# A change to a kernel

A Trainium2 kernel in raw Bass. Each change is traced through the code before it is run; then its result is given, and at the end why.

## The inputs

The reference program's inputs, by name, type and shape:

~~~text
x: float32 [32, 32, 128]
ctx_1024: float32 [32, 257, 128]
mask_1x1xSxS2_ik1: int32 [1, 1, 32, 257]
L0_xattn_Wq: float32 [128, 128]
L0_xattn_Wk: float32 [128, 128]
L0_xattn_Wv: float32 [128, 128]
L0_xattn_Wo: float32 [128, 128]
L0_xattn_bo: float32 [128]
L0_attn_q1_w: float32 [128, 128]
L0_attn_q1_b: float32 [128]
L0_attn_k1_w: float32 [128, 128]
L0_attn_k1_b: float32 [128]
L0_attn_k2_w: float32 [128, 128]
L0_attn_k2_b: float32 [128]
L0_attn_gw_w: float32 [8, 1]
L0_attn_gw_b: float32 [1]
L0_attn_sw_w: float32 [8, 1]
L0_attn_sw_b: float32 [1]
L0_attn_cp_w: float32 [128, 128]
L0_attn_cp_b: float32 [128]
L0_ffn_router_w: float32 [16, 128]
L0_ffn_bias: float32 [16]
L0_ffn_gate_w: float32 [16, 128, 128]
L0_ffn_up_w: float32 [16, 128, 128]
L0_ffn_down_w: float32 [16, 128, 128]
L0_ffn_sh_gate_w: float32 [128, 256]
L0_ffn_sh_up_w: float32 [128, 256]
L0_ffn_sh_down_w: float32 [256, 128]
L1_xattn_wq: float32 [128, 128]
L1_xattn_bq: float32 [128]
L1_xattn_wk: float32 [128, 128]
L1_xattn_bk: float32 [128]
L1_xattn_wv: float32 [128, 128]
L1_xattn_bv: float32 [128]
L1_xattn_wo: float32 [128, 128]
L1_xattn_bo: float32 [128]
L1_xattn_wnq: float32 [8, 8]
L1_xattn_bnq: float32 [8]
L1_xattn_wnk: float32 [8, 8]
L1_xattn_bnk: float32 [8]
L1_xattn_temperature: float32 [16, 1, 1]
L1_xattn_gamma: float32 [128]
L1_attn_w_qkv: float32 [384, 128]
L1_attn_w_proj: float32 [128, 128]
L1_attn_b_proj: float32 [128]
L1_attn_w_dwc: float32 [128, 3]
L1_attn_b_dwc: float32 [128]
L1_ffn_Wq: float32 [128, 128]
L1_ffn_routers: float32 [255, 128]
L1_ffn_leaf_keys: float32 [256, 128]
L1_ffn_leaf_values: float32 [256, 128]
L1_ffn_Wout_w: float32 [128, 128]
L1_ffn_Wout_b: float32 [128]
L2_attn_Wq: float32 [128, 128]
L2_attn_Wk: float32 [128, 128]
L2_attn_Wv: float32 [128, 128]
L2_attn_Wo: float32 [128, 128]
L2_attn_lambda_q1: float32 [8]
L2_attn_lambda_k1: float32 [8]
L2_attn_lambda_q2: float32 [8]
L2_attn_lambda_k2: float32 [8]
L2_ffn_Wg: float32 [128, 16]
L2_ffn_w1: float32 [16, 128, 512]
L2_ffn_w2: float32 [16, 512, 128]
L3_xattn_Wq: float32 [128, 128]
L3_xattn_b_q: float32 [128]
L3_xattn_Wk: float32 [128, 128]
L3_xattn_b_k: float32 [128]
L3_xattn_Wv: float32 [128, 128]
L3_xattn_b_v: float32 [128]
L3_xattn_Wo: float32 [128, 128]
L3_xattn_b_o: float32 [128]
L3_attn_Wk: float32 [128, 128]
L3_attn_Wq: float32 [128, 128]
L3_attn_Wv: float32 [128, 128]
L3_attn_Wo: float32 [128, 128]
L3_attn_bo: float32 [128]
L3_attn_kln_w: float32 [8]
L3_attn_kln_b: float32 [8]
L3_attn_qln_w: float32 [8]
L3_attn_qln_b: float32 [8]
L3_ffn_gate_w: float32 [128, 8]
L3_ffn_gate_b: float32 [8]
L3_ffn_w1: float32 [8, 128, 512]
L3_ffn_b1: float32 [8, 512]
L3_ffn_w2: float32 [8, 512, 128]
L3_ffn_b2: float32 [8, 128]
L3_ffn_ws1: float32 [128, 512]
L3_ffn_bs1: float32 [512]
L3_ffn_ws2: float32 [512, 128]
L3_ffn_bs2: float32 [128]
~~~

## The kernel

This version passes the check below. Parts that the changes do not touch are left out, as marked.

~~~python
from contextlib import ExitStack
import numpy as np
import concourse.bass as bass
from concourse import mybir
F32 = mybir.dt.float32
BF16 = mybir.dt.bfloat16
I32 = mybir.dt.int32
ALU = mybir.AluOpType
ACT = mybir.ActivationFunctionType
AX = mybir.AxisListType
P = 128
B, Q = 32, 32
T = B * Q
KEYS = 257
NT = T // P
HB = 512
HALVES = (0, 1)
HD = 8
LN_EPS = 1e-5
SHAPE_SCALE = float(1.0 / np.sqrt(np.float32(HD)))
# ... lines 21 to 23 left out
GROUPS = {"mean": P, "head_mean": HD, "pair_mean": 2 * HD}
# ... lines 25 to 36 left out
WIDX = {n: i for i, n in enumerate([w for w, _ in WEIGHTS] + MORE_WEIGHTS)}
VECTORS = [
    "L0_xattn_bo", "L0_attn_q1_b", "L0_attn_k1_b", "L0_attn_k2_b", "L0_attn_cp_b",
    "L0_attn_gw_w", "L0_attn_gw_b", "L0_attn_sw_w", "L0_attn_sw_b",
    "L1_xattn_bq", "L1_xattn_bk", "L1_xattn_bv", "L1_xattn_bo", "L1_xattn_bnq", "L1_xattn_bnk",
    "L1_xattn_temperature", "L1_xattn_gamma", "L1_attn_b_proj", "L1_attn_b_dwc",
    "L1_ffn_Wout_b", "L3_xattn_b_q", "L3_xattn_b_k", "L3_xattn_b_v", "L3_xattn_b_o",
    "L3_attn_bo", "L3_attn_kln_w", "L3_attn_kln_b", "L3_attn_qln_w", "L3_attn_qln_b", "L3_ffn_bs2",
]
VIDX = {n: i for i, n in enumerate(VECTORS)}
def rope_tables():
    inv_freq = (1.0 / np.float32(10000.0) ** (np.arange(0, HD, 2, dtype=np.float32) / HD)).astype(np.float32)
    pos = np.arange(Q, dtype=np.float32)
    freqs = np.repeat(pos[:, None] * inv_freq[None, :], 2, axis=-1).astype(np.float32)
    sv = ((np.arange(0, HD, 2, dtype=np.float32) + np.float32(0.4 * HD)) / np.float32(1.4 * HD)).astype(np.float32)
    power = ((pos - Q // 2) / np.float32(512.0)).astype(np.float32)
    scale = (sv[None, :] ** power[:, None]).astype(np.float32)
    scale = np.concatenate([scale, scale], axis=-1)
# ... lines 55 to 60 stand in the diff
    head, col = p // HD, c // HD
    rot = np.zeros((P, P), np.float32)
    for i in range(0, P, 2):
        rot[i + 1, i] = -1.0
# ... lines 65 to 70 stand in the diff
        "in_four": (p % 32) // HD == c // 32,
        "causal_cap": np.where(q32 <= p % 32, BIG, -BIG),
        "causal_keep": (p % 32) <= q32,
        "q_of": p % 32 == q32,
        "own_head": p // 32 == (c % 32) // HD,
        "batch_of": p // 32 == np.arange(4)[None, :],
        "ones": np.ones((P, P)),
        "same_head": head == col,
        "same_batch": p // 32 == c // 32,
        "own_eight": (p % 32) // HD == q32 // HD,
        "head_mean": (head == col) / HD,
        "pair_mean": (p // 16 == c // 16) / 16.0,
        "in_two": (p % 32) // 16 == np.arange(64)[None, :] // 32,
        "rot": rot,
        "rope": np.concatenate(rope, axis=1),
        "until_row": (p // 32 == c // 32) & (p <= c),
        "key_back": np.broadcast_to(np.arange(KEYS)[None, :] - 512.0, (P, KEYS)),
        "slot_iota": np.broadcast_to(np.arange(T)[None, :], (P, T)),
        "slot_of": p + P * np.arange(NT)[None, :],
        "until": p <= c,
        "before16": np.broadcast_to((np.arange(16)[None, :] < np.arange(16)[:, None]).reshape(1, 256), (P, 256)),
        "rest16": np.broadcast_to(15.0 - np.arange(16)[None, :], (P, 16)),
        "in_eight": (p % 64) // HD == np.arange(256)[None, :] // 32,
        "side": np.where(p % 64 >= 32, p % 32 // 12, -1) == np.arange(2)[None, :],
# ... lines 95 to 100 stand in the diff
def part_selectors(n):
    r = np.arange(3 * n)[None, :, None] % n == np.arange(n)[:, None, None]
    return np.ascontiguousarray(np.broadcast_to(r, (n, 3 * n, P))).astype(mybir.dt.np(BF16))
CONST_COLS = {}
_at = 0
for _name, _block in constant_blocks().items():
    CONST_COLS[_name] = (_at, _block.shape[1])
    _at += _block.shape[1]
CONST_WIDTH = _at
EARLY = CONST_COLS["ones"][0]
FAMILIES = {
    "q_projected": [(n, 2) for n in ("l0x_q", "l0a_q", "l1x_qa", "l1f_q", "l2a_q", "l3x_q", "l3a_q")],
    "k_projected": [(n, 2) for n in ("l0x_k", "l0a_k", "l2a_k", "l3a_k")],
    "v_projected": [(n, 2) for n in ("l2a_v")],
    "v_copied": [(n, 2) for n in ("l1a_vc", "l2a_vc")],
    "q_copied": [(n, 2) for n in ("l0x_qc", "l1f_qc", "l2a_qc", "l2f_xl", "l3a_qc")],
    "k_copied": [(n, 3 if n == "l2f_xp" else 2) for n in ("l0x_kc", "l2a_kc", "l2f_xp", "l3a_kc")],
# ... lines 118 to 159 left out
    "group_multiplied": [("l1a_w", 2), ("l2f_y", 8)],
    "group_taken": [("l1a_m", 2)],
    "counts_ready": [("l1a_num", 2), ("l2f_pre", 1)],
    "gates_multiplied": [("l1f_g", 4), ("l2f_row", 2)],
    "tokens_placed": [("l1f_lp", 1), ("l2f_disp", 8)],
    "tokens_mixed": [("l1f_r", 2), ("l2f_out", 2)],
    "operands_spread": [("l0a_wide", 4)],
    "second_scores": [("l0b_scores", 4), ("l2x_s", 8)],
    "second_masked": [("l0b_masked", 8), ("l2x_hit", 8)],
    "second_kept": [("l0b_pt", 4), ("l2x_sim", 8)],
    "second_outputs": [("l0b_o", 4), ("l2x_pv", 8)],
    "second_taken": [("l0b_o_read", 4), ("l2x_x", 8)],
    "second_values": [("l0b_vs", 4), ("l2x_hc", 8)],
    "ctx_c0": [("l1x_c0", 64), ("l2x_c0", 64), ("l2f_v0", 32), ("l3x_c0", 64)],
    "ctx_c1": [("l1x_c1", 64), ("l2x_c1", 64), ("l2f_v1", 32), ("l3x_c1", 64)],
    "ctx_c2": [("l1x_c2", 64), ("l2x_c2", 64), ("l2f_v2", 32), ("l3x_c2", 64)],
    "ctx_c3": [("l1x_c3", 64), ("l2x_c3", 64), ("l2f_v3", 32), ("l3x_c3", 64)],
# ... lines 177 to 183 stand in the diff
    _n = 0
    for _name, _count in _members:
        FAMILY[_name] = (_family, _n)
        _n += _count
def build(nc, io):
    ctx = ExitStack()
    with ctx:
        def sb(name, shape, dt=F32):
            return ctx.enter_context(nc.sbuf_tensor(name, shape, dt))
        sems = {}
        def sem(name):
            name = FAMILY.get(name, (name, 0))[0]
            if name not in sems:
                sems[name] = ctx.enter_context(nc.semaphore(name))
            return sems[name]
        def since(name, n):
            return n + FAMILY.get(name, (name, 0))[1]
        ps = ctx.enter_context(nc.psum_tensor("ps", [P, 8, HB], F32))
# ... lines 202 to 206 left out
        SCRATCH = sb("SCRATCH", [P, 6, T])
        A0, A1, A2, A3, A4, A5 = (SCRATCH[:, i, :] for i in range(6))
        TOK = sb("TOK", [P, NT, P])
        CT32 = sb("CT32", [P, B, Q])
        SHARED = sb("SHARED", [P, 12416])
        def part_of_shared(at, pattern, **sizes):
            n = int(np.prod(list(sizes.values())))
            return SHARED[:, at:at + n].rearrange(pattern, **sizes)
        MASKED = part_of_shared(0, "p (b c) -> p b c", b=B, c=P)
        SM = part_of_shared(4096, "p (r h k) -> p r h k", r=2, h=32, k=Q)
        PR = part_of_shared(6144, "p (r h k) -> p r h k", r=2, h=32, k=Q)
        PT = part_of_shared(8192, "p (r c) -> p r c", r=2, c=2 * HB)
        OM = part_of_shared(10240, "p (r c) -> p r c", r=2, c=2 * HB)
        KALL = part_of_shared(0, "p (b k) -> p b k", b=B, k=KEYS)
        QB = part_of_shared(B * KEYS, "p (b c) -> p b c", b=16, c=2 * P)
        DIFF = sb("DIFF", [P, 2, 16, Q])
        ST = sb("ST", [P, 4, 64])
        def cst(name):
            a, n = CONST_COLS[name]
            return CST[:, a:a + n]
# ... lines 227 to 230 left out
        def half(x, h):
            return x[:, h * HB:(h + 1) * HB]
        def tile4(x, t):
            return x[:, t * P:(t + 1) * P].rearrange("p (b q) -> p b q", b=4)
        def over(x, axis, n):
            y = x.unsqueeze(axis)
            shape = list(y.shape)
            shape[axis] = n
            return y.broadcast_to(shape)
# ... lines 240 to 244 left out
        LASTT = sb("LASTT", [P, B])
        MBIAS = sb("MBIAS", [P, KEYS], BF16)
        SELQ = sb("SELQ", [P, 2 * P], BF16)
        MASKI = sb("MASKI", [P, KEYS], I32)
        INVT = sb("INVT", [P, 1])
        HEADS = sb("HEADS", [P, 2, P])
        PX = sb("PX", [P, 2, 4, KEYS])
# ... lines 252 to 258 left out
        def by_columns(pe, out, lhs, rhs):
            for c in range(0, P, 32):
                m = pe.matmul(out[c:c + 32], lhs[:, c:c + 32], rhs, start=True, stop=True)
# ... lines 262 to 281 left out
        def inverse_scalar(act, name, n, mat, bank, eps):
            for h in HALVES:
                act.wait_ge(sem(name + "_var"), since(name + "_var", 2 * n + h + 1))
                w4 = 4 * P // GROUPS[mat]
                act.activation(ROOT[:, h, 0:w4], ps[:, bank + h, 0:w4], ACT.Sqrt, bias=eps).then_inc(sem(name + "_sd"), 1)
# ... lines 287 to 302 left out
        def norm_scalar(act, name, n, xc, sq, mat, eps, bank=0, between=None):
# ... lines 304 to 310 left out
            inverse_scalar(act, name, n, mat, bank + 2, eps)
            if between:
                between(1)
        def norm_vector(dve, name, n, src, xc, sq, mat, out, out_ready, bank=0, between=None):
            for h in HALVES:
                dve.wait_ge(sem(name + "_mean"), since(name + "_mean", 2 * n + h + 1))
                dve.tensor_tensor(half(xc, h), half(src, h), ps[:, bank + h, :], ALU.subtract).then_inc(sem(name + "_xc"), 1)
# ... lines 318 to 322 left out
            for h in HALVES:
                dve.wait_ge(sem(name + "_spread"), since(name + "_spread", 2 * n + h + 1))
                dve.tensor_tensor(half(out, h), half(xc, h), ps[:, bank + h, :], ALU.mult).then_inc(sem(out_ready), 1)
# ... lines 326 to 341 left out
        def spread(pool, name, src, ready, base=0, out=MASKED):
            for t in range(NT):
                if t % 4 == 0:
                    pool.wait_ge(sem(ready), since(ready, base + t // 4 + 1))
                pool.tensor_tensor(out[:, 4 * t:4 * t + 4, :].rearrange("p b (h q) -> p b h q", h=4),
                                   over(tile4(src, t), 2, 4),
                                   over(cst("in_four").rearrange("p (h q) -> p h q", h=4), 1, 4),
# ... lines 349 to 380 left out
        def block_take(dve, name, out, u, width=P):
            n = width // Q
            dve.wait_ge(sem(name + "_o"), since(name + "_o", u + 1))
            own = cst("in_four" if n == 4 else "in_two")
# ... lines 385 to 395 left out
        def block_softmax_vector(dve, name, out):
            for u in range(PAIRS + 2):
# ... lines 398 to 409 left out
                if 1 <= u <= PAIRS:
# ... lines 411 to 422 left out
                    if name == "l2a":
                        two = pr.rearrange("p (h j) k -> p h j k", j=2)
                        diff = DIFF[:, n % 2]
                        dve.scalar_tensor_tensor(out=diff, in0=two[:, :, 1], scalar=NEG_LAMBDA[:], in1=two[:, :, 0],
# ... lines 427 to 440 left out
        VBD = part_of_shared(4096, "p (b c) -> p b c", b=B, c=P)
        SMH = part_of_shared(8192, "p (r c) -> p r c", r=2, c=2 * HB)
        PTH = part_of_shared(10240, "p (r c) -> p r c", r=2, c=2 * HB)
        def heads_values_tensor(pe, bank, src, weight, u):
            own = weight.rearrange("p (g h d) -> p h g d", g=4, h=4)
            for b in range(8):
                n = 8 * u + b
                for h in range(4):
                    m = pe.matmul(ps[32 * h:32 * h + 32, bank, b * Q:(b + 1) * Q], src[:, n * Q:(n + 1) * Q], own[:, h],
                                  start=True, stop=True)
            return m
        def heads_values_scalar(act, out, bank):
            for h in range(4):
                m = act.activation(out.rearrange("p b (g h d) -> p h (b g) d", g=4, d=HD)[:, h],
                                   ps[:, bank, 0:2 * P].rearrange("p (c d) -> p c d", d=HD),
                                   ACT.Copy, scale=cst("batch_of")[:, h:h + 1])
            return m
        def heads_products(pe, masked, other, u, after=None):
            if after is not None:
                for g in range(4):
                    pe.matmul(ps[:, g, 0:2 * P], SELQ[32 * g:32 * g + 32, 0:P], over(after[32 * g:32 * g + 32, :], 1, 8),
                              start=True, stop=False, skip_group_check=True)
            for b in range(8):
                n = 8 * u + b
                for g in range(4):
                    m = pe.matmul(ps[:, g, b * Q:(b + 1) * Q], masked[32 * g:32 * g + 32, n, :],
                                  other[32 * g:32 * g + 32, n * Q:(n + 1) * Q], start=(after is None), stop=True,
                                  skip_group_check=True)
            return m
        def heads_outputs(pe, bank, values, pt):
            for b in range(8):
                for g in range(4):
                    m = pe.matmul(ps[32 * g:32 * g + 32, bank, b * Q:(b + 1) * Q], values[:, b, 32 * g:32 * g + 32],
                                  pt[:, (8 * g + b) * Q:(8 * g + b + 1) * Q], start=True, stop=True)
            return m
        def heads_sums(pe, bank, pt):
            for g in range(4):
                m = pe.matmul(ps[32 * g:32 * g + 32, bank, 2 * P:4 * P], cst("own_head")[:, 0:32], pt[:, g * 2 * P:(g + 1) * 2 * P],
# ... lines 479 to 529 left out
        def l0x_tensor(pe):
# ... lines 531 to 551 left out
            for h in HALVES:
                pe.wait_ge(sem("l0x_y"), since("l0x_y", 2 * h + 2))
                pe.matmul(ps[:, h, :], w("L0_xattn_Wo"), half(A5, h), start=True, stop=True).then_inc(sem("l0x_out"), 1)
        def l0x_scalar(act):
# ... lines 556 to 564 left out
            for h in HALVES:
                act.wait_ge(sem("l0x_q"), since("l0x_q", h + 1))
                act.activation(half(A4, h), ps[:, 6 + h, :], ACT.Copy, scale=SHAPE_SCALE).then_inc(sem("l0x_qc"), 1)
            heads_scalar(act, "l0x", vtile)
        def l0x_vector(dve):
# ... lines 570 to 572 left out
            ln_vector(dve, 0)
            dve.wait_ge(sem("ld_small"), since("ld_small", 16 * SMALL_LOADS))
            dve.tensor_tensor(HEADS[:, 0, :], WNQ[:], cst("same_head"), ALU.mult)
            dve.tensor_tensor(HEADS[:, 1, :], WNK[:], cst("same_head"), ALU.mult)
            dve.drain().then_inc(sem("heads_masked"), 1)
            dve.reciprocal(INVT[:], vec("L1_xattn_temperature"))
            dve.wait_ge(sem("heads_folded"), since("heads_folded", 1))
            dve.tensor_copy(WNQ[:], ps[:, 5, 0:P])
            dve.tensor_copy(WNK[:], ps[:, 5, P:2 * P])
            dve.tensor_tensor(BN[:, 0:1], ps[:, 5, 2 * P:2 * P + 1], vec("L1_xattn_bnq"), ALU.add)
            dve.tensor_tensor(BN[:, 1:2], ps[:, 5, 2 * P + 1:2 * P + 2], vec("L1_xattn_bnk"), ALU.add)
            heads_vector(dve, "l0x", A5)
            add_to_residual(dve, "l0x_out", (0, 1), vec("L0_xattn_bo"))
        def l0x_gpsimd(pool):
            pool.wait_ge(sem("ld_cst"), since("ld_cst", 32))
            spread(pool, "l0x", A4, "l0x_qc")
        SQD = float(np.sqrt(np.float32(HD)))
# ... lines 590 to 596 stand in the diff
        PTXB = sb("PTXB", [P, 8 * KEYS])
        MASKEDB = part_of_turns(4096, "p (b c) -> p b c", b=B, c=P)
        VBDB = part_of_shared(8192, "p (r b c) -> p r b c", r=2, b=8, c=P)
        PTB = PTXB[:, 0:4 * HB].rearrange("p (r c) -> p r c", r=2)
        RT = sb("RT", [P, 12, P])
        def half_tok(x, h):
            return x[:, 4 * h:4 * h + 4, :].rearrange("p t c -> p (t c)")
        def l0a_tensor(pe):
            def vtile(u):
                if u >= 2:
                    pe.wait_ge(sem("l0a_vs"), since("l0a_vs", u - 1))
                heads_values_tensor(pe, 4 + u % 2, XN, cst("ident"), u).then_inc(sem("l0a_hv"), 1)
            def gates(x, weight, bank, some):
                for t in some:
                    m = by_columns(pe, ps[:, bank, 16 * t:16 * t + 16], x[:, t * P:(t + 1) * P], weight)
                return m
            ln_tensor(pe, 1)
# ... lines 614 to 630 left out
            for h in HALVES:
                for i, x, bank in ((1, A2, 2), (2, TOK[:].rearrange("p t c -> p (t c)"), 0)):
                    pe.wait_ge(sem("l0a_wide"), since("l0a_wide", 2 * h + i))
                    for t in range(4 * h, 4 * h + 4):
                        m = pe.transpose(ps[:, bank + h, t % 4 * P:(t % 4 + 1) * P], x[:, t * P:(t + 1) * P], cst("ident"))
# ... lines 636 to 639 left out
            for u in range(PAIRS + 2):
# ... lines 641 to 652 left out
                if u < PAIRS:
# ... lines 654 to 657 left out
                    heads_products(pe, MASKEDB, A4, u).then_inc(sem("l0b_scores"), 1)
# ... lines 659 to 673 left out
            for h in HALVES:
                pe.wait_ge(sem("l0a_yy"), since("l0a_yy", h + 1))
                pe.matmul(ps[:, h, :], w("L0_attn_cp_w"), half(A5, h), start=True, stop=True).then_inc(sem("l0a_out"), 1)
        def l0a_scalar(act):
# ... lines 678 to 684 left out
            for h in HALVES:
                act.wait_ge(sem("l0a_k2"), since("l0a_k2", h + 1))
                act.activation(half(A5, h), ps[:, h, :], ACT.Sigmoid, bias=K2B[:], scale=K2_SCALE).then_inc(sem("l0a_k2s"), 1)
# ... lines 688 to 701 left out
        def l0a_vector(dve):
            head16 = cst("same_head").rearrange("p (k g) -> p k g", g=HD)[:, :, 0]
# ... lines 704 to 721 left out
            for h in HALVES:
                dve.tensor_scalar(half(A4, h), half(A0, h), 1.0 / SQD, None, ALU.mult)
# ... lines 724 to 728 left out
            def wide(x):
                return x.rearrange("p (c d) -> p c d", d=HD)
            for h in HALVES:
                c = slice(64 * h, 64 * h + 64)
                dve.tensor_tensor(wide(half(A2, h)), over(RT[:, 4, c], 2, HD), over(RT[:, 1, c], 2, HD),
                                  ALU.mult).then_inc(sem("l0a_wide"), 1)
                dve.tensor_copy(wide(half_tok(TOK, h)), over(RT[:, 3, c], 2, HD)).then_inc(sem("l0a_wide"), 1)
# ... lines 736 to 740 left out
            for h in HALVES:
                dve.scalar_tensor_tensor(out=half(A4, h), in0=half(A4, h), scalar=0.02, in1=half(A4, h), op0=ALU.mult,
# ... lines 743 to 755 left out
            for u in range(PAIRS + 2):
# ... lines 757 to 768 left out
                if u >= 2:
                    n = u - 2
                    c = slice(2 * n * P, (2 * n + 2) * P)
                    dve.tensor_copy(batches(A5[:, c])[:, :, 0:1], batches(A2[:, c])[:, :, 0:1])
                    dve.wait_ge(sem("l0b_o"), since("l0b_o", n + 1))
                    dve.tensor_tensor(batches(A5[:, c])[:, :, 1:Q], batches(A2[:, c])[:, :, 1:Q],
# ... lines 775 to 779 left out
        def l0a_gpsimd(pool):
            spread(pool, "l0b", A5, "l0a_k2s", 0, MASKEDB)
# ... lines 782 to 784 left out
        EW = part_of_turns(0, "p (e a n) -> p e a n", e=E0, a=3, n=P)
# ... lines 786 to 822 left out
        def route_tensor(pe, weight, n, bank=0, tiles=range(NT)):
            for t in tiles:
                m = by_columns(pe, ps[:, bank, t * n:(t + 1) * n], XN[:, t * P:(t + 1) * P], weight)
            return m
        def turn_parts_tensor(pe, rows, name, bank=0):
            pe.wait_ge(sem(name + "_parts"), since(name + "_parts", 1))
            for t in range(NT):
                m = pe.matmul(ps[0:rows, bank + t // 4, (t % 4) * P:(t % 4 + 1) * P], PARTS[:, t, 0:rows], IDB[:], start=True, stop=True)
                if t % 4 == 3:
                    m.then_inc(sem(name + "_turned"), 1)
        def turn_parts_scalar(act, rows, name, bank=0):
            for h in HALVES:
                act.wait_ge(sem(name + "_turned"), since(name + "_turned", h + 1))
                act.copy(half(COMBT, h)[0:rows], ps[0:rows, bank + h, :]).then_inc(sem(name + "_combt"), 1)
        LEAD = 6
        def l0f_tensor(pe):
# ... lines 839 to 861 left out
            def down(e):
                for h in HALVES:
# ... lines 864 to 867 left out
                    pe.matmul(ps[:, 6 + h, :], EW[:, e, 2, :], half(UNIT[:, e % UNITS], h), start=(e == 0), stop=(e == E0 - 1),
                              skip_group_check=True).then_inc(sem("l0f_down"), 1)
# ... lines 870 to 980 left out
                for h in HALVES:
                    pool.wait_ge(sem("l0f_silu"), since("l0f_silu", 2 * e + h + 1))
                    pool.wait_ge(sem("l0f_upc"), since("l0f_upc", 2 * e + h + 1))
                    if e >= UNITS:
                        pool.wait_ge(sem("l0f_down"), since("l0f_down", 2 * (e - UNITS) + h + 1))
                    pool.tensor_tensor(half(UNIT[:, e % UNITS], h), half(SILU[:, e % 2], h), half(UP[:, e % 2], h),
                                       ALU.mult).then_inc(sem("l0f_unit"), 1)
        def l0f_sync(sp):
            def experts(k, a, b):
                sp.dma_start(EW[:, a:b].rearrange("p e a n -> p e (a n)"),
                             io["l0f_w"][a:b].rearrange("e p c -> p e c")).then_inc(sem("l0f_w%d" % k), 16)
            sp.wait_ge(sem("x_ready"), since("x_ready", 4))
            experts(0, 0, 2)
            experts(1, 2, 10)
            sp.dma_start(SEL, io["l0f_sel"].rearrange("e p c -> p e c")).then_inc(sem("l0f_sel"), 16)
            sp.wait_ge(sem("l0b_o"), since("l0b_o", PAIRS))
            experts(2, 10, E0)
# ... lines 998 to 1004 stand in the diff
        OUTS = PX[:].rearrange("p r g k -> p (r g k)")[:, 0:2 * HB].rearrange("p (r c) -> p r c", r=2)
        SUMS = PX[:].rearrange("p r g k -> p (r g k)")[:, 2 * HB:3 * HB].rearrange("p (r c) -> p r c", r=2)
        QUADS = sb("QUADS", [P, 2, 4, P], BF16)
        ROWS = sb("ROWS", [P, 8, P], BF16)
        MAXP = sb("MAXP", [P, 2, P], BF16)
        MAXR = sb("MAXR", [P, 2, 2 * P], BF16)
        NEGP = sb("NEGP", [P, 3, P], BF16)
        LEFTQ = sb("LEFTQ", [P, 16])
        MASKL = sb("MASKL", [Q, P], BF16)
        VLF = sb("VLF", [P, B])
        BO = sb("BO", [P, 1])
        def ctx_loads(sp, n):
            for d in range(B // 2):
                if d >= RING:
                    sp.wait_ge(sem(n + "_kv"), since(n + "_kv", 2 * (d - RING) + 2))
                r = d % RING
                if n == "l3x" and d < RING:
                    sp.wait_ge(sem("l2f_y"), since("l2f_y", DUOS - RING + 1 + d))
                sp.dma_start(CB[:, 2 * r:2 * r + 2, :], io["ctx"][:, 2 * d:2 * d + 2, :]).then_inc(sem(n + "_c%d" % r), 16)
        def kv_tensor(pe, n, wk, wv, b):
            r, p = b % 8, b % 2
            if p == 0:
                pe.wait_ge(sem(n + "_c%d" % (r // 2)), since(n + "_c%d" % (r // 2), 16 * (b // 8) + 16))
            if b == 0:
                pe.wait_ge(sem(n + "_vlc"), since(n + "_vlc", 1))
            if b >= 2:
                pe.wait_ge(sem(n + "_kev"), since(n + "_kev", b - 1))
            pe.matmul(ps[:, 4 + p, 0:KEYS], wk, CB[:, r, :], start=True, stop=True).then_inc(sem(n + "_k"), 1)
            if b >= 2:
                pe.wait_ge(sem(n + "_vev"), since(n + "_vev", b - 1))
            for c in range(2):
                m = pe.matmul(ps[:, 6 + p, c * P:(c + 1) * P], CB[:, r, c * P:(c + 1) * P], wv, start=True, stop=True)
            m.then_inc(sem(n + "_kv"), 1)
        def kv_scalar(act, n, func, bias, b):
            act.wait_ge(sem(n + "_k"), since(n + "_k", b + 1))
# ... lines 1040 to 1046 stand in the diff
        def last_vector(dve, n, bo):
            dve.wait_ge(sem(n + "_vl"), since(n + "_vl", 1))
            dve.tensor_copy(VLF[:], ps[:, 4, 0:B])
            dve.tensor_tensor(BO[:], ps[:, 4, B:B + 1], vec(bo), ALU.add)
            dve.drain().then_inc(sem(n + "_vlc"), 1)
        def scores_tensor(pe, n, masked, b):
            pe.wait_ge(sem(n + "_qb"), since(n + "_qb", b // 4 + 1))
            pe.wait_ge(sem(n + "_kev"), since(n + "_kev", b + 1))
            if b >= 1:
                pe.wait_ge(sem(n + "_mx"), since(n + "_mx", b))
            if b >= 5 and b % 4 == 1:
                pe.wait_ge(sem(n + "_ng"), since(n + "_ng", (b - 1) // 4))
            if masked:
                for g in range(4):
                    pe.matmul(ps[:, g, 0:KEYS], SELQ[32 * g:32 * g + 32, 0:P], MBIAS[32 * g:32 * g + 32, :], start=True, stop=False)
            for g in range(4):
                s = g % 2 * P
                m = pe.matmul(ps[:, g, 0:KEYS], QB[32 * g:32 * g + 32, b % 16, s:s + P], KALL[32 * g:32 * g + 32, b, :],
                              start=not masked, stop=True)
            m.then_inc(sem(n + "_a"), 1)
        def scores_vector(dve, n, b):
            dve.wait_ge(sem(n + "_a"), since(n + "_a", b + 1))
            dve.tensor_reduce(NEGMAX[:, 4 * b:4 * b + 4], ps[:, 0:4, 0:KEYS], AX.X, ALU.max, negate=True).then_inc(sem(n + "_mx"), 1)
        def parts_gpsimd(pool, n, k):
            pool.wait_ge(sem(n + "_mx"), since(n + "_mx", 4 * k + 4))
# ... lines 1072 to 1087 left out
        def turn_tensor(pe, n, k):
            pe.wait_ge(sem(n + "_pt"), since(n + "_pt", k + 1))
            pe.wait_ge(sem(n + "_mx"), since(n + "_mx", min(4 * k + 5, B)))
# ... lines 1091 to 1098 left out
        def turned_tensor(pe, n, masked, b):
            pe.wait_ge(sem(n + "_ng"), since(n + "_ng", b // 4 + 1))
            if b == 0:
                pe.wait_ge(sem(n + "_kev"), since(n + "_kev", B))
            else:
                pe.wait_ge(sem(n + "_ex"), since(n + "_ex", b))
            for c in range(2):
                for r in range(2):
                    pe.matmul(ps[:, 4 + r, c * 2 * P:(c + 1) * 2 * P], KALL[64 * r:64 * r + 64, b, c * P:(c + 1) * P],
                              QB[64 * r:64 * r + 64, b % 16, :], start=(c == 0), stop=False, skip_group_check=True)
            if masked:
                for c in range(2):
                    for r in range(2):
                        rows = slice(64 * r, 64 * r + 64)
                        m = pe.matmul(ps[:, 4 + r, c * 2 * P:(c + 1) * 2 * P], QUADS[rows, c, b % 4, :], MAXR[rows, b // 4 % 2, :],
                                      start=False, stop=True, skip_group_check=True)
            else:
                for r in range(2):
                    rows = slice(64 * r + 32, 64 * r + 64)
                    m = pe.matmul(ps[:, 4 + r, :].rearrange("p (c k) -> p c k", c=2), QUADS[rows, 0, b % 4, :],
                                  over(MAXR[rows, b // 4 % 2, :], 1, 2), start=False, stop=True, skip_group_check=True)
            m.then_inc(sem(n + "_st"), 1)
        def turned_scalar(act, n, b):
            act.wait_ge(sem(n + "_st"), since(n + "_st", b + 1))
            if b >= 2:
                act.wait_ge(sem(n + "_od"), since(n + "_od", b - 1))
            act.activation(PTX[:, b % 2], ps[:, 4:6, :], ACT.Exp).then_inc(sem(n + "_ex"), 1)
        def values_tensor(pe, n, b):
            m, s = b // 2, b % 2 * P
            bank = 6 + m % 2
            pe.wait_ge(sem(n + "_ex"), since(n + "_ex", b + 1))
            if b == 0:
# ... lines 1131 to 1151 stand in the diff
            two = SUMS[:, m % 2, :].rearrange("p (x h c) -> p x h c", x=4, h=2)
            pool.tensor_tensor(two, four[:, :, 0:2], four[:, :, 2:4], ALU.add)
            pool.drain()
            pool.tensor_tensor(SCRATCH[:, 3:5, 2 * m * Q:(2 * m + 2) * Q].rearrange("p x (b q) -> p x b q", b=2),
                               two[:, :, 0].rearrange("p (x b) q -> p x b q", x=2),
                               two[:, :, 1].rearrange("p (x b) q -> p x b q", x=2), ALU.add).then_inc(sem(n + "_yo"), 1)
        def spread_gpsimd(pool, n, t):
            if t >= 4:
                pool.wait_ge(sem(n + "_st"), since(n + "_st", 4 * t - 12))
            pool.tensor_tensor(QB[:, 4 * (t % 4):4 * (t % 4) + 4, :].rearrange("p b (h q) -> p b h q", h=8),
                               over(tile4(A1, t), 2, 8), over(cst("in_eight").rearrange("p (h q) -> p h q", h=8), 1, 4),
                               ALU.mult).then_inc(sem(n + "_qb"), 1)
        def product_gpsimd(pool, n):
            pool.wait_ge(sem(n + "_kev"), since(n + "_kev", B))
            pool.tensor_tensor(A0.rearrange("p (b q) -> p b q", q=Q), A1.rearrange("p (b q) -> p b q", q=Q),
                               KALL[:, :, KEYS - 1:KEYS].broadcast_to([P, B, Q]), ALU.mult).then_inc(sem(n + "_pr"), 1)
        def rows_vector(dve, n):
# ... lines 1169 to 1179 left out
        def last_scores_tensor(pe, n, masked, h):
# ... lines 1181 to 1183 left out
            pe.matmul(ps[:, h, :], cst("same_head"), half(A0, h), start=True, stop=False, skip_group_check=True)
            if masked:
                pe.matmul(ps[:, h, :], MASKL[:], over(SELQ[0:Q, 0:Q], 1, 16), start=False, stop=False, skip_group_check=True)
            out = ps[:, h, :].rearrange("p (o e q) -> p e o q", o=2, e=8)
            for e in range(8):
                for j in range(3):
                    m = pe.matmul(out[:, e], ROWS[:, e, :], NEGP[:, j, 2 * h * Q:(2 * h + 2) * Q].rearrange("p (o q) -> p o q", o=2),
                                  start=False, stop=(e == 7 and j == 2), skip_group_check=True)
            m.then_inc(sem(n + "_ls"), 1)
        def last_scalar(act, n, h):
            act.wait_ge(sem(n + "_ls"), since(n + "_ls", h + 1))
            act.activation(half(A5, h), ps[:, h, :], ACT.Exp).then_inc(sem(n + "_el"), 1)
        def last_gpsimd(pool, n, h):
            pool.wait_ge(sem(n + "_el"), since(n + "_el", h + 1))
            pool.tensor_tensor(half(A1, h).rearrange("p (b q) -> p b q", q=Q), half(A5, h).rearrange("p (b q) -> p b q", q=Q),
                               over(VLF[:, 16 * h:16 * h + 16], 2, Q), ALU.mult).then_inc(sem(n + "_tl"), 1)
        PIECES = ((0, 8), (8, 16), (16, 24), (24, 28), (28, B))
        def finish_vector(dve, n, x):
# ... lines 1202 to 1215 stand in the diff
            pe.wait_ge(sem(n + "_q0"), since(n + "_q0", 2))
            for b in range(*SEGMENTS[2]):
                kv_tensor(pe, n, wk, wv, b)
                if b in EARLY_SCORES:
                    scores_tensor(pe, n, masked, EARLY_SCORES[b])
            turn_tensor(pe, n, 0)
            scores_tensor(pe, n, masked, 5)
            for i in range(B + 1):
                if i < B:
                    turned_tensor(pe, n, masked, i)
                if i % 4 == 3 and i + 1 < B:
                    turn_tensor(pe, n, (i + 1) // 4)
                if i >= 1:
                    values_tensor(pe, n, i - 1)
                if i + LAG < B:
# ... lines 1231 to 1236 stand in the diff
            for i in range(B):
                turned_scalar(act, n, i)
                if i in (27, 28):
                    last_scalar(act, n, i - 27)
        def ctx_vector(dve, n):
            for b in range(*SEGMENTS[2]):
                kv_vector(dve, n, b)
                if b in EARLY_SCORES:
                    scores_vector(dve, n, EARLY_SCORES[b])
            turn_vector(dve, n, 0)
            for i in range(B + 2):
                if i + LAG - 1 < B:
                    scores_vector(dve, n, i + LAG - 1)
                if i % 4 == 3 and i + 1 < B:
                    turn_vector(dve, n, (i + 1) // 4)
                if i == 26:
                    dve.drain()
# ... lines 1254 to 1258 left out
        def ctx_gpsimd(pool, n):
# ... lines 1260 to 1266 left out
            for i in range(B + 2):
                if i % 4 == 2 and i + 2 < B:
# ... lines 1269 to 1302 left out
        def l1x_vector(dve):
            def kv(segment):
                if segment == 0:
                    last_vector(dve, "l1x", "L1_xattn_bo")
                    dve.tensor_copy(MASKL[:], MBIAS[0:Q, KEYS - 1:KEYS].broadcast_to([Q, P]))
# ... lines 1308 to 1342 left out
        def l1a_tensor(pe):
# ... lines 1344 to 1374 left out
            for h in HALVES:
# ... lines 1376 to 1382 left out
                for t in range(4 * h, 4 * h + 4):
                    for b in range(4):
                        n = (4 * t + b) * Q
                        for g in range(4):
                            m = pe.matmul(ps[32 * g:32 * g + 32, 4 + h, n % HB:n % HB + Q], KVX[:, t, b, g, :], A0[:, n:n + Q],
                                          start=True, stop=True)
                m.then_inc(sem("l1a_num"), 1)
            for h in HALVES:
# ... lines 1391 to 1393 left out
                pe.matmul(out, WCONV[:, 1, :], y, start=True, stop=False, skip_group_check=True)
                pe.matmul(out[:, :, 1:Q], WCONV[:, 0, :], y[:, :, 0:Q - 1], start=False, stop=False, skip_group_check=True)
                pe.matmul(out[:, :, 0:Q - 1], WCONV[:, 2, :], y[:, :, 1:Q], start=False, stop=True,
                          skip_group_check=True).then_inc(sem("l1a_out"), 1)
# ... lines 1398 to 1419 left out
        def l1a_vector(dve):
# ... lines 1421 to 1429 left out
            def heads(x):
                return x.rearrange("p (c d) -> p c d", d=HD)
            for h in HALVES:
                dve.wait_ge(sem("l1a_qkv"), since("l1a_qkv", h + 1))
                for x, at in ((0, P), (1, 0)):
                    dve.tensor_scalar(POS[:, x, 4 * h:4 * h + 4, :], ps[:, 4 - 4 * h:8 - 4 * h, at:at + P], 0.0, 1e-6,
                                      ALU.max, ALU.add).then_inc(sem("l1a_r"), 1)
            for h in HALVES:
# ... lines 1438 to 1445 left out
                dve.tensor_tensor(heads(half_tok(POS[:, 0], h)), heads(cube), over(total, 2, HD), ALU.mult).then_inc(sem("l1a_kf"), 1)
# ... lines 1447 to 1451 left out
            for h in HALVES:
# ... lines 1453 to 1471 left out
                dve.tensor_tensor(heads(cube), heads(cube), over(total, 2, HD), ALU.mult).then_inc(sem("l1a_qf"), 1)
# ... lines 1473 to 1477 left out
        CX = part_of_turns(0, "p (r b k) -> p r b k", r=4, b=4, k=KEYS)
        CTOK = part_of_turns(4 * 4 * KEYS, "p (r b c n) -> p r b c n", r=4, b=4, c=2, n=P)
        SIM = part_of_shared(4104, "p (r k) -> p r k", r=2, k=KEYS)
        HIT = part_of_shared(4618, "p (r k) -> p r k", r=2, k=KEYS)
        HITT = part_of_shared(5646, "p (r c n) -> p r c n", r=2, c=2, n=P)
        FOUND = part_of_shared(6158, "p (r n) -> p r n", r=2, n=P)
        SQC = part_of_shared(10240, "p (r b k) -> p r b k", r=2, b=4, k=KEYS)
# ... lines 1485 to 1495 left out
        def norms_tensor(pe, t, bank):
            pe.wait_ge(sem("l2x_sc"), since("l2x_sc", t + 1))
            for b in range(4):
                m = pe.matmul(ps[32 * b:32 * b + 32, bank, 0:KEYS], cst("ones")[:, 0:32], SQC[:, t % 2, b, :], start=True, stop=True)
            m.then_inc(sem("l2x_np"), 1)
        def roots_scalar(act, t, bank):
            act.wait_ge(sem("l2x_np"), since("l2x_np", t + 1))
            act.activation(RNB[:, t, :], ps[:, bank, 0:KEYS], ACT.Sqrt).then_inc(sem("l2x_nr"), 1)
# ... lines 1504 to 1584 left out
        def l2x_tensor(pe):
            ln_tensor(pe, 6)
            pe.wait_ge(sem("xn_ready"), since("xn_ready", 14))
            for t in range(NT + 2):
                if t < NT:
# ... lines 1590 to 1593 left out
                    for b in range(4):
                        n = (4 * t + b) * Q
                        m = pe.matmul(ps[32 * b:32 * b + 32, p, 0:KEYS], XN[:, n:n + Q], CX[:, t % 4, b, :], start=True, stop=True)
# ... lines 1597 to 1636 left out
        def l2x_vector(dve):
# ... lines 1638 to 1650 left out
            for t in range(NT + 2):
                if t < NT:
# ... lines 1653 to 1657 left out
                    dve.scalar_tensor_tensor(out=sim, in0=ps[:, p, 0:KEYS], scalar=RL[:, t // 4, t % 4:t % 4 + 1], in1=RNB[:, t, :],
# ... lines 1659 to 1667 left out
                if 1 <= t <= NT:
# ... lines 1669 to 1672 left out
                    dve.scalar_tensor_tensor(out=FOUND[:, p, :], in0=LASTB[:, u, :], scalar=HIT[:, p, KEYS - 1:KEYS],
# ... lines 1674 to 1683 left out
        LROW = sb("LROW", [P, 4, HD])
# ... lines 1685 to 1700 left out
        def l2a_scalar(act):
# ... lines 1702 to 1715 left out
            for h in HALVES:
                act.wait_ge(sem("l2a_y"), since("l2a_y", 2 * h + 2))
                act.activation(half(A1, h), half(A4, h), ACT.Square).then_inc(sem("l2a_sq"), 1)
            inverse_scalar(act, "l2a", 0, "pair_mean", 0, EPS[:, 0:1])
        def l2a_vector(dve):
# ... lines 1721 to 1730 left out
            def rotate(x, bank, k, out, done, scale):
                for h in HALVES:
# ... lines 1733 to 1735 left out
                    dve.tensor_tensor(batches(half(out, h)), batches(ps[:, bank + h, :]), over(rope[:, k + 1], 1, 16), ALU.mult)
                    dve.tensor_tensor(batches(half(A5, h)), batches(half(x, h)), over(rope[:, k], 1, 16), ALU.mult)
                    dve.drain()
                    dve.tensor_tensor(half(out, h), half(out, h), half(A5, h), ALU.add)
# ... lines 1740 to 1746 left out
            block_softmax_vector(dve, "l2a", A4)
            inverse_vector(dve, "l2a", 0, A1, "pair_mean")
            for h in HALVES:
                dve.wait_ge(sem("l2a_spread"), since("l2a_spread", h + 1))
                dve.scalar_tensor_tensor(out=half(A0, h), in0=half(A4, h), scalar=1.0 - LAMBDA_INIT, in1=ps[:, 4 + h, :],
# ... lines 1752 to 1757 left out
        DISPATCH = part_of_shared(0, "p (t s) -> p t s", t=NT, s=HB).bitcast(BF16)
        COLLECT = part_of_shared(4096, "p (s t) -> p s t", s=NT, t=HB).bitcast(BF16)
        XPARTS = part_of_shared(8192, "p (r t c) -> p r t c", r=3, t=NT, c=64).bitcast(BF16)
        YPARTS = part_of_shared(9728, "p (r t c) -> p r t c", r=3, t=NT, c=64).bitcast(BF16)
        W8 = part_of_turns(0, "p (r c) -> p r c", r=8, c=1024)
# ... lines 1763 to 1780 left out
        def l2f_tensor(pe):
# ... lines 1782 to 1788 left out
            pe.matmul(ps[:, 1, 0:P], UNTB[:, 0, :], OHB[:], start=True, stop=False, skip_group_check=True)
            for t in range(NT - 1):
                m = pe.matmul(ps[:, 1, 16 * t + 16:P].rearrange("p (t e) -> p t e", e=16), UNTB[:, 1, :],
                              over(OHB[:, 16 * t:16 * t + 16], 1, NT - 1 - t), start=False, stop=(t == NT - 2), skip_group_check=True)
# ... lines 1793 to 1851 left out
        def l2f_scalar(act):
# ... lines 1853 to 1857 left out
            for r in range(1, 3):
                act.wait_ge(sem("l2f_xl"), since("l2f_xl", r))
                act.copy(XPARTS[:, r], as_tiles((A5, A3)[r - 1])).then_inc(sem("l2f_xp"), 1)
# ... lines 1861 to 1875 left out
        def l2f_vector(dve):
            dve.tensor_copy(UNTB[:, 0, :], cst("until"))
            dve.tensor_copy(UNTB[:, 1, :], cst("ones"))
# ... lines 1879 to 1897 left out
            dve.tensor_tensor(as_tiles(A5), ps[:, 4:6, :].rearrange("p h (t c) -> p (h t) c", t=4), XPARTS[:, 0],
# ... lines 1899 to 1913 left out
            for t in range(NT):
                dve.tensor_scalar(DISPATCH[:, t, :], cst("slot_iota"), slot[:, t:t + 1], None,
                                  ALU.is_equal).then_inc(sem("l2f_disp"), 1)
                if t == 3:
                    dve.wait_ge(sem("l2f_xp"), since("l2f_xp", 2))
                    dve.tensor_tensor(as_tiles(A3), as_tiles(A5), XPARTS[:, 1], ALU.subtract).then_inc(sem("l2f_xl"), 1)
# ... lines 1920 to 1922 left out
            for j in range(DUOS):
                left, y = A4[:, 0:P], ps[:, 4 + j % 2, 0:P]
# ... lines 1925 to 1941 left out
        def l2f_sync(sp):
            def load(j, at, name):
                q = j % 4
                sp.dma_start(W8[:, 2 * q:2 * q + 2, at:at + 512],
                             io["l2f_w"][2 * j:2 * j + 2, :, at:at + 512].rearrange("e p c -> p e c")).then_inc(sem("l2f_%s%d" % (name, q)), 16)
# ... lines 1947 to 1989 left out
        def l3a_tensor(pe):
# ... lines 1991 to 2000 left out
            norm_tensor(pe, "hn", 1, A4, A1, "head_mean", "l3a_kc", 0, (4, 2, 4), lambda k: vtile(2 + k))
            pe.wait_ge(sem("l3a_kn"), since("l3a_kn", 2))
            heads_tensor(pe, "l3a", A4, lambda u: None)
            for h in HALVES:
                pe.wait_ge(sem("l3a_y"), since("l3a_y", 2 * h + 2))
                pe.matmul(ps[:, h, :], w("L3_attn_Wo"), half(A5, h), start=True, stop=True).then_inc(sem("l3a_out"), 1)
        def l3a_scalar(act):
# ... lines 2008 to 2014 left out
            for h in HALVES:
                act.wait_ge(sem("l3a_k"), since("l3a_k", h + 1))
                act.copy(half(A4, h), ps[:, 6 + h, :]).then_inc(sem("l3a_kc"), 1)
# ... lines 2018 to 2020 left out
        def l3a_vector(dve):
            ln_vector(dve, 10)
            for n, x, name, scale in ((0, A3, "q", SHAPE_SCALE), (1, A4, "k", None)):
# ... lines 2024 to 2033 left out
            heads_vector(dve, "l3a", A5)
# ... lines 2035 to 2038 left out
        W3 = part_of_turns(0, "p (e c) -> p e c", e=E3 - 1, c=1024)
# ... lines 2040 to 2049 left out
        def l3f_tensor(pe):
# ... lines 2051 to 2069 left out
            def down(n):
                for h in HALVES:
# ... lines 2072 to 2075 left out
                    pe.matmul(ps[:, 6 + h, :], w3(n // 4)[:, 512 + n % 4 * P:512 + (n % 4 + 1) * P], half(UNIT3[:, n % 8], h),
                              start=(n == 0), stop=(n == N3 - 1), skip_group_check=True).then_inc(sem("l3f_down"), 1)
# ... lines 2078 to 2093 left out
            for h in HALVES:
                for k in range(3):
                    pe.matmul(ps[:, 6 + h, :], B2P[:, k, :], half(COMBT, h)[0:3 * E3], start=False, stop=False,
                              skip_group_check=True)
# ... lines 2098 to 2182 left out
        def _(sp):
# ... lines 2184 to 2212 left out
        def _(pe):
# ... lines 2214 to 2216 left out
        def _(act):
# ... lines 2218 to 2220 left out
        def _(dve):
# ... lines 2222 to 2229 left out
        def _(pool):
            for part in parts:
                part[3](pool)
def kernel(**inputs):
# ... lines 2234 to 2246 left out
    for n in VECTORS:
        x = f[n].reshape(-1)
        if n == "L1_xattn_temperature":
            x = np.repeat(x, HD)
# ... lines 2251 to 2254 left out
    arrays["mask"] = f["mask_1x1xSxS2_ik1"].reshape(Q, KEYS)
    arrays["wnq"] = np.tile(f["L1_xattn_wnq"], (P // HD, P // HD))
    arrays["wnk"] = np.tile(f["L1_xattn_wnk"], (P // HD, P // HD))
    arrays["ctx_tok"] = ctx[:, :2 * P].reshape(B, 2, P, P).transpose(2, 0, 1, 3)
    arrays["ctx_last"] = ctx[:, KEYS - 1].reshape(NT, 4, P).transpose(1, 0, 2).reshape(4, NT * P)
    arrays["ctx_last_t"] = ctx[:, KEYS - 1].T
# ... lines 2261 to 2263 left out
    arrays["lrow"] = np.broadcast_to(lam[None], (P, 4 * HD))
# ... lines 2265 to 2287 left out
    io["last_rows"] = nc.dram_tensor("last_rows", (B, P), F32).ap()
# ... lines 2289 to 2291 left out
    return np.ascontiguousarray(r.results[0]["out_x"].T).reshape(B, Q, P)
~~~

## The check

Each version is built for the chip and then run in the instruction-level simulator with its race detector on. The run must end, and the outputs must be finite and agree with the reference within bounds. A version can fail by a data race, a semaphore race, a deadlock, NaN or inf, wrong values, a read of memory that it has not written, or a refusal by the build. The simulator fills memory that was never written with NaN and refuses most reads of bytes that still belong to an earlier tile. The race detector takes semaphore waits and drains, with what follows from them, as order. Queue order serves between TensorE's matmuls and transposes, except in the row-tile case below; on another engine it does not order a compute instruction's write after an earlier compute instruction's read, whatever the distance. It also counts as data races, when nothing orders them, two engines on one PSUM bank and 32-partition quadrant, reads included; two matmuls from different row tiles of one tiling mode into one bank and quadrant; and two Pool instructions in which different Q7 cores both read or both write the same 16 partitions, the cores being counted from each operand's start partition. A wait on an engine's compute instruction covers its earlier compute instructions. Most reads of SBUF or PSUM bytes last written under another tensor's name are refused, padding included.

## Change 1, to the kernel above

~~~diff
--- before.py
+++ after.py
@@ -55,6 +55,7 @@
     c, s = np.cos(freqs), np.sin(freqs)
     inv = np.float32(1.0) / scale
     return [x.T.astype(np.float32) for x in (c * scale, s * scale, c * inv, s * inv)]
+SUM_ROW = np.array([16, 17, 14, 15])
 def constant_blocks():
     p = np.arange(P)[:, None]
     c = np.arange(P)[None, :]
@@ -65,6 +66,7 @@
         rot[i, i + 1] = 1.0
     rope = [np.tile(x, (P // HD, 1)) for x in rope_tables()]
     q32 = np.arange(Q)[None, :]
+    c2 = np.arange(2 * P)[None, :]
     blocks = {
         "ident": p == c,
         "mean": np.full((P, P), 1.0 / P),
@@ -95,6 +97,8 @@
         "quad_row": np.where((p % 64 >= 32) & (p % 32 < 24), p % 32 % 12 // 3, -1) == np.arange(4)[None, :],
         "eight_row": p % 32 // 4 == np.arange(8)[None, :],
         "head_row": (p // 32 == (c % 32) // HD) & (p % 4 == c // 32),
+        "fours": np.where(c2 < P, p % 32 // HD == c2 // 32, p % 32 == SUM_ROW[c2 % P // 32]),
+        "sum_row": (p // 32 == c // 32) & (p % 32 == SUM_ROW[c % 32 // HD]),
         "expert_back": np.broadcast_to(np.arange(16)[None, :] - 64.0, (P, 16)),
     }
     return {k: np.ascontiguousarray(v, dtype=np.float32) for k, v in blocks.items()}
@@ -177,7 +181,7 @@
     **{"ctx_" + s: [("l1x_" + s, n), ("l3x_" + s, n)] for s, n in (
         ("k", B), ("kev", B), ("kv", B), ("vev", B), ("vl", 1), ("vlc", 1), ("q0", 2), ("qb", 8), ("a", B), ("mx", B),
         ("pt", 8), ("tu", 8), ("ng", 8), ("st", B), ("ex", B), ("od", B), ("fx", 16), ("yo", 16), ("pr", 1), ("nt", 1),
-        ("ls", 2), ("el", 2), ("tl", 2), ("att", 5))},
+        ("ls", 2), ("el", 2), ("tl", 2), ("dn", 5), ("att", 5))},
 }
 FAMILY = {}
 for _family, _members in FAMILIES.items():
@@ -590,7 +594,7 @@
         K2_SCALE = float(0.02 / np.sqrt(np.float32(P)))
         GB = sb("GB", [P, 2, P // HD])
         K2B = sb("K2B", [P, 1])
-        TURNS = sb("TURNS", [P, 4 * 4 * (KEYS + 2 * P)])
+        TURNS = sb("TURNS", [P, B * 2 * 4 * 34])
         def part_of_turns(at, pattern, **sizes):
             n = int(np.prod(list(sizes.values())))
             return TURNS[:, at:at + n].rearrange(pattern, **sizes)
@@ -998,7 +1002,7 @@
         RING = 4
         LAG = 6
         CB = PTXB[:].rearrange("p (b k) -> p b k", b=8)
-        VALL = part_of_turns(0, "p (b c) -> p b c", b=B, c=2 * P)
+        VALL = part_of_turns(0, "p (b x c) -> p b x c", b=B, x=8, c=34)
         PTX = PTXB[:, 0:4 * HB].rearrange("p (u r c) -> p u r c", u=2, r=2)
         RX = sb("RX", [P, 2, P])
         NEGMAX, NEGROW = RX[:, 0, :], RX[:, 1, :]
@@ -1040,7 +1044,11 @@
             act.activation(KALL[:, b, :], ps[:, 4 + b % 2, 0:KEYS], func, bias=bias).then_inc(sem(n + "_kev"), 1)
         def kv_vector(dve, n, b):
             dve.wait_ge(sem(n + "_kv"), since(n + "_kv", b + 1))
-            dve.tensor_copy(VALL[:, b, :], ps[:, 6 + b % 2, 0:2 * P]).then_inc(sem(n + "_vev"), 1)
+            if b == 0:
+                dve.memset(VALL[:, :, :, 16:18], 1.0)
+            two = ps[:, 6 + b % 2, 0:2 * P].rearrange("p (x u d) -> p x u d", x=8, u=2)
+            dve.tensor_copy(VALL[:, b, :, 0:16], two[:, :, 0])
+            dve.tensor_copy(VALL[:, b, :, 18:34], two[:, :, 1]).then_inc(sem(n + "_vev"), 1)
         def last_tensor(pe, n, wv, wo, bv):
             pe.matmul(ps[:, 4, 0:B], wv, LASTT[:], start=True, stop=True)
             pe.matmul(ps[:, 4, B:B + 1], wo, vec(bv), start=True, stop=True).then_inc(sem(n + "_vl"), 1)
@@ -1131,21 +1139,21 @@
                 pe.wait_ge(sem(n + "_vev"), since(n + "_vev", B))
             if b % 2 == 0 and m >= 2:
                 pe.wait_ge(sem(n + "_fx"), since(n + "_fx", m - 1))
-            for x in range(2):
-                for c in range(2):
-                    for g in range(4):
-                        lhs = VALL[:, b, c * P + 32 * g:c * P + 32 * g + 32] if x == 0 else cst("ones")[:, 0:32]
-                        i = pe.matmul(ps[32 * g:32 * g + 32, bank, 2 * x * P + s:2 * x * P + s + P], lhs,
-                                      PTX[:, b % 2, g // 2, c * 2 * P + g % 2 * P:c * 2 * P + g % 2 * P + P],
-                                      start=(s == 0 and x == 0 and c == 0), stop=(c == 1), skip_group_check=True)
+            for c in range(2):
+                for u in range(2):
+                    for t in range(4):
+                        at = c * 2 * P + t % 2 * P + 64 * u
+                        i = pe.matmul(ps[32 * t:32 * t + 32, bank, s + 64 * u:s + 64 * u + 64], VALL[:, b, 4 * c + t, 2 * u:2 * u + 32],
+                                      PTX[:, b % 2, t // 2, at:at + 64],
+                                      start=(s == 0 and c == 0 and u == 0), stop=(c == 1), skip_group_check=True)
             i.then_inc(sem(n + "_od"), 1)
         def values_vector(dve, n, m):
             dve.wait_ge(sem(n + "_od"), since(n + "_od", 2 * m + 2))
             if m >= 2:
                 dve.wait_ge(sem(n + "_yo"), since(n + "_yo", m - 1))
-            dve.tensor_tensor(OUTS[:, m % 2, :].rearrange("p (x c) -> p x c", x=4),
-                              ps[:, 6 + m % 2, :].rearrange("p (x c) -> p x c", x=4),
-                              over(cst("in_four"), 1, 4), ALU.mult).then_inc(sem(n + "_fx"), 1)
+            dve.tensor_tensor(OUTS[:, m % 2, :].rearrange("p (x s c) -> p x s c", x=2, s=2),
+                              over(ps[:, 6 + m % 2, 0:2 * P].rearrange("p (s c) -> p s c", s=2), 1, 2),
+                              over(cst("fours").rearrange("p (x c) -> p x c", x=2), 2, 2), ALU.mult).then_inc(sem(n + "_fx"), 1)
         def values_gpsimd(pool, n, m):
             pool.wait_ge(sem(n + "_fx"), since(n + "_fx", m + 1))
             four = OUTS[:, m % 2, :].rearrange("p (x h c) -> p x h c", x=4, h=4)
@@ -1202,14 +1210,21 @@
             c = slice(PIECES[x][0] * Q, PIECES[x][1] * Q)
             h = PIECES[x][0] // 16
             dve.wait_ge(sem(n + "_el"), since(n + "_el", h + 1))
-            dve.wait_ge(sem(n + "_yo"), since(n + "_yo", PIECES[x][1] // 2))
-            dve.tensor_tensor(A4[:, c], A4[:, c], A5[:, c], ALU.add)
+            dve.wait_ge(sem(n + "_dn"), since(n + "_dn", x + 1))
+            dve.tensor_tensor(A4[:, c], ps[:, 2 + h, c.start % HB:(c.stop - 1) % HB + 1], A5[:, c], ALU.add)
             dve.wait_ge(sem(n + "_tl"), since(n + "_tl", h + 1))
             dve.tensor_tensor(A3[:, c], A3[:, c], A1[:, c], ALU.add)
             dve.drain()
             dve.reciprocal(A4[:, c], A4[:, c])
             dve.drain()
             dve.tensor_tensor(A2[:, c], A3[:, c], A4[:, c], ALU.mult).then_inc(sem(n + "_att"), 1)
+        def sums_tensor(pe, n, x):
+            a, b = PIECES[x][0] * Q, PIECES[x][1] * Q
+            if x == 0:
+                pe.wait_ge(sem(n + "_mx"), since(n + "_mx", B))
+            pe.wait_ge(sem(n + "_yo"), since(n + "_yo", PIECES[x][1] // 2))
+            pe.matmul(ps[:, 2 + a // HB, a % HB:(b - 1) % HB + 1], cst("sum_row"), A4[:, a:b],
+                      start=True, stop=True).then_inc(sem(n + "_dn"), 1)
         SEGMENTS = ((0, 12), (12, 24), (24, B))
         EARLY_SCORES = {25: 0, 26: 1, 27: 2, 28: 3, 29: 4}
         def ctx_tensor(pe, n, wk, wv, masked):
@@ -1231,6 +1246,9 @@
                     scores_tensor(pe, n, masked, i + LAG)
                 if i in (27, 28):
                     last_scores_tensor(pe, n, masked, i - 27)
+                if i in (27, 28, 29, 31):
+                    sums_tensor(pe, n, {27: 0, 28: 1, 29: 2, 31: 3}[i])
+            sums_tensor(pe, n, 4)
         def ctx_scalar(act, n, func, bias):
             for b in range(*SEGMENTS[2]):
                 kv_scalar(act, n, func, bias, b)
~~~

### Trace

1. The hunks in diff order.
 - `SUM_ROW` and `c2` are added, and constants `fours` [128,256] and `sum_row` [128,128] enter CST.
 - A semaphore member `dn` (5) joins the l1x/l3x family.
 - TURNS grows from 8208 to 8704 columns.
 - VALL becomes [b, x=8, c=34].
 - `kv_vector` gains a memset of columns 16:18 and splits its copy in two.
 - `values_tensor` writes 256 columns of bank 6 or 7.
 - `values_vector` reads those 256 columns twice under `fours`.
 - `finish_vector` reads PSUM bank `2 + h` after `dn` instead of reading A4 after `yo`.
 - A new `sums_tensor` on TensorE writes bank 2 or 3.
 - `ctx_tensor` calls it at i = 27, 28, 29, 31 and after the loop.

2. Sizes. VALL needs 32·8·34 = 8704 columns, exactly TURNS. Growth is 496·4 + 384·4 = 3520 bytes per partition; the total cannot be formed from the printed lines.

3. Does the stationary slice hold the right rows? One x block is values 0:16 (heads 0, 1), ones at 16:18, values 18:34 (heads 2, 3). For u=0 the slice is 0:32, so ones fall on rows 16, 17. For u=1 it is 2:34, so ones fall on rows 14, 15 and heads 2, 3 on rows 16 to 31. `SUM_ROW` = [16, 17, 14, 15] agrees, and the value mask `p % 32 // HD == c2 // 32` keeps heads 0, 1 on rows 0 to 15. The moving slice `at` = c·256 + t%2·128 + 64u picks the heads 2u, 2u+1. The numbers agree.

4. Are all those bytes written first? At b=0 the memset fills 16:18 for every b, and the copies fill 0:16 and 18:34. The increment of `_vev` sits on the last copy, which covers the earlier DVE instructions, and `values_tensor` waits for `_vev` = B at b=0. The memset now touches all of TURNS at once. It follows a wait on `_kv` ≥ 1, a TensorE increment that covers the earlier TensorE reads of EW or W8. Other users of TURNS at that point stand in lines left out.

5. Accumulation in bank 6 or 7. `start` holds only for s=0, c=0, u=0, once in each quadrant t. The Trainium skill's page on PSUM says that such a matmul clears the bits over its bank and quadrants; the slices u=1 and s=128 then overwrite, and c=1 adds. `values_vector` reads only 0:256, all written. This closes.

6. `values_vector` shapes: OUTS is [x2, s2, c128], in0 broadcasts over x, in1 over s. The Pool fold then puts values in A3 and masked sums in A4, nonzero only on the `SUM_ROW` rows. `sum_row` spreads each to the 8 channels of its head within the quadrant. The arithmetic closes.

7. `sums_tensor` by hand.
 - x=0: a=0, b=256, bank 2, columns 0:256.
 - x=1: 256..512, bank 2, 256:512.
 - x=2: 512..768, bank 3, 0:256.
 - x=3: 768..896, bank 3, 256:384.
 - x=4: 896..1024, bank 3, 384:512.

 Scores also use banks 2 and 3; the last, b=31, is at i=25, and x=0 waits `_mx` = B, so the score reads are over. The bank of `turn_tensor` is in lines left out.

8. Is the removed `_yo` wait still met in `finish_vector`? TensorE waits `_yo` for the same piece before the matmul that raises `dn`, and DVE waits `dn` = x+1, so Pool's writes to A3 and A4 are ordered. The write to A4 comes after the matmul read it. This closes.

9. Do two pieces in one bank keep the engines apart? `finish_vector(x)` reads `ps[:, 2 + h, ...]` after `dn` ≥ x+1 only. `sums_tensor(x+1)` waits `_yo` alone (and `_mx` for x=0); no wait there names `_att` or any other sign that DVE has finished reading. So piece 1's matmul into bank 2 may run while piece 0 is read from bank 2, and piece 3's into bank 3 while piece 2 is read. Disjoint columns do not help: the Trainium skill's PSUM page has a TensorE write and a VectorE read on one bank and quadrant collide whatever the address.

10. Could waits elsewhere order them? Take piece 2 in bank 3.
 - To come after `sums_tensor(3)` at i=31, DVE would need `dn` ≥ 4 or `_od` = 32. The first is waited by `finish_vector(3)`, the second by `values_vector(15)`.
 - To come before `sums_tensor(4)`, the read must precede the increment of `_fx` in `values_vector(15)`, which leads to `_yo` = 16. Nothing fits between that wait on `_od` and its own instruction.
 - Placed after `values_vector(15)`, the read meets `sums_tensor(4)`, already released by `_yo`.
 - Placed before it, the read meets `sums_tensor(3)`. That has waited only up to `_yo` = 14 and `_fx` = 14, so the read would have to precede `values_vector(13)`.

 For piece 0, the wait `_od` = 28 in `values_vector(13)` does not cover `sums_tensor(1)`, which is issued after `values_tensor(27)` in the same trip. If pieces run in ascending order, piece 0 would have to follow `values_vector(14)`, or precede something `sums_tensor(1)` depends on. The first is incompatible with piece 2 before `values_vector(13)` if pieces run in ascending order. The exact DVE placement is in lines left out, but only a contrived one escapes.

11. Deadlock? `sums_tensor(2)` at i=29 follows `values_tensor(28)`, which needs `_fx` 13; `sums_tensor(3)` needs `_yo` 14. Both precede the finish steps that depend on them in any natural DVE order. No cycle is shown.

12. Weighing: values, shapes and initialisation hold. The fault is TensorE writing one piece into a bank from which VectorE reads another, with no wait back from DVE. The forecast is a data race reported on PSUM bank 2 or 3 during the l1x context attention.

Verdict before the run: it fails with a data race (chance of passing: 6 in 100).

### Result

The version failed with a data race.

~~~text
PsumBankConflict: PSUM bank conflict (core 0): PE WRITE(ps) and the earlier DVE READ(ps) both use PSUM bank 2, partitions 0-31, and nothing orders them: the earlier instruction is DVE instruction #326 and engine PE is only synchronized with DVE instructions through #324.
Prior Instruction I-9557 : DVE TensorTensor wait:S[ctx_dn]>=1 out=[dt.float32@SCRATCH_set+4096:[[6144, 128], [1, 256]]] in=[dt.float32@ps_set+1024:[[4096, 128], [1, 256]], dt.float32@SCRATCH_set+5120:[[6144, 128], [1, 256]]] op=AluOpType.add 
Current Instruction I-3496 :  PE Matmult wait:S[ctx_yo]>=8 out=[dt.float32@ps_set+1280:[[4096, 128], [1, 256]]] in=[dt.float32@SCRATCH_set+4352:[[6144, 128], [1, 256]], dt.float32@CST_set+4075:[[4219, 128], [1, 128]]] start_tensor_calc=True stop_tensor_calc=True tile_size=(128, 128) tile_position=(0, 0)  update:S[ctx_dn]++1
~~~

## Trying a fix

Step 9 found this. DVE #326, waiting `ctx_dn`>=1, is `finish_vector(0)` reading `ps` bank 2; the matmul waiting `ctx_yo`>=8 is `sums_tensor(1)`, and TensorE is synchronized only through #324. Pieces 3 and 4 share bank 3, and all three get an `_att` wait.

~~~diff
--- before.py
+++ after.py
@@ -1223,4 +1223,6 @@
             if x == 0:
                 pe.wait_ge(sem(n + "_mx"), since(n + "_mx", B))
+            if PIECES[x][0] % 16:
+                pe.wait_ge(sem(n + "_att"), since(n + "_att", x))
             pe.wait_ge(sem(n + "_yo"), since(n + "_yo", PIECES[x][1] // 2))
             pe.matmul(ps[:, 2 + a // HB, a % HB:(b - 1) % HB + 1], cst("sum_row"), A4[:, a:b],
~~~

Pieces 1, 3 and 4 now wait for `_att` = 1, 3 and 4, each raised after the preceding piece's PSUM read. The next `_att` increment needs the `dn` of that same matmul, so the count is safe. The main risk is a deadlock at i = 31 if `finish_vector(2)` stands behind `values_vector(15)` in left-out lines, which is unlikely. A later hidden fault is possible, but the patch should pass. Chance of passing: 83 in 100.

The patched version passed the check.

The run confirms that the `_att` waits remove the reported conflict and bring no deadlock; the patched version was not run on a chip. The patch cures the fault. `_att` rises only after piece x−1's `_tl` wait, reciprocal and last multiply, later than the PSUM read itself, so the wait orders more than the fault needs. The waits for pieces 3 and 4 were not tested alone. The deadlock risk named in the forecast rested on left-out lines and did not occur.

## Why change 1 failed

The deciding rule is in the Trainium skill's page on PSUM and in the check: two engines on one bank and quadrant conflict even at disjoint columns. Before the change `finish_vector` read its sums from A4 in SBUF after `_yo`, and no sum matmul stood in this place, so these lines shared no PSUM bank.

On a chip an overlap would raise PSUM_COLLISION and mostly give the reader wrong data, by the same page.

The trace in hindsight. The forecast was right, by the real cause, and step 9 decided it. One false wording, in step 4: "touches all of TURNS at once"; the memset writes columns 16:18 of each block, 32·8·2 = 512 of 8704 columns. Step 10 rested on the DVE placement in lines left out; the result settles it for pieces 0 and 1. Its conflict in bank 3 between piece 2 and later pieces was not shown by a run, and the patched version orders those pieces by `_att` 3 and 4. Step 7's doubt about the bank of `turn_tensor` lies in left-out lines; the patched version still sums into banks 2 and 3 and passed.

To carry over. When a change makes TensorE write successive pieces into one PSUM bank and quadrant that VectorE reads piece by piece, check that each further write there is ordered against the reads of the earlier pieces, by a direct wait or through other waits, even at disjoint columns.
